# A change to a kernel

A Trainium2 kernel in Tile. Each change is traced through the code before it is run; then its result is given, and at the end why.

## The inputs

From the reference program:

~~~python
kernel_name = 'mk_decoder_preln_d1_seqx_r4_0e5453'
~~~

The reference program's inputs, by name, type and shape:

~~~text
x: float32 [8, 512, 256]
ctx_1024: float32 [8, 512, 256]
L0_attn_W_A: float32 [16, 256]
L0_attn_W_V: float32 [256, 256]
L0_attn_W_O: float32 [256, 256]
L0_attn_b_O: float32 [256]
L0_xattn_WK: float32 [256, 256]
L0_xattn_WV: float32 [256, 256]
L0_xattn_WQ: float32 [256, 256]
L0_ffn_router_w: float32 [256, 16]
L0_ffn_wg_r: float32 [16, 256, 64]
L0_ffn_wu_r: float32 [16, 256, 64]
L0_ffn_wd_r: float32 [16, 64, 256]
L0_ffn_wg_s: float32 [2, 256, 128]
L0_ffn_wu_s: float32 [2, 256, 128]
L0_ffn_wd_s: float32 [2, 128, 256]
~~~

## The kernel

This version passes the check below.

~~~python
from contextlib import ExitStack, nullcontext
import concourse.bass as bass
import concourse.tile as tile
from concourse import mybir
from concourse._compat import with_exitstack
from concourse.masks import make_causal_mask, make_identity
F32 = mybir.dt.float32
I32 = mybir.dt.int32
AF = mybir.ActivationFunctionType
ALU = mybir.AluOpType
AX = mybir.AxisListType
PSUM = bass.MemoryType.PSUM
DRAM = bass.MemoryType.DRAM
P = 128
B, S, D = 8, 512, 256
NT = S // P
KC = D // P
H, HD = 16, 16
NE = 16
MR = 64
NRT = NE * MR // P
NMT = NRT + 2
NSH = 2
GROUPS = ((0, 1, 2, 3, 4, 5, 6), (7,))
MIXED = 5
STAY = (4, 5, 6, 7)
XW = D + 2
FAR = float(1 << 16)
QT = 4
def n_tiles(g):
    n = (len(GROUPS[g]) * S * 2 + NE * (P - 1)) // P
    return -(-n // QT) * QT
EPS = 1e-5
ZW = P + S
HPT = 4
MASKED = -1e30
def merged(*lists):
    at = [((i + 0.5) / len(x), n, i) for n, x in enumerate(lists) for i in range(len(x))]
    return [lists[n][i] for _, n, i in sorted(at)]
def idle(n):
    return [lambda: None] * n
def named(names, steps):
    names = names.split()
    assert len(names) == len(steps)
    return dict(zip(names, steps))
BACK = "c00 c01 s0 c10 c11 s1 p0 p1 t20 sc0 sc1 t21 pt0 sc2 pt1 at0 sc3 at1 pt2 at2 pt3 t30 at3 t31 lg rt rk sd0 sd1 sd2 sd3 sd4 sd5 sd6 sd7"
FRONT = "tr0 tr1 z v0 v1 q0 q1 cv0 cv1 bias"
ORDER = """
c00 c01 s0 c10 c11 s1 +tr0 +tr1 -rk +v0 -h0 p0 p1 -sd0 -sd1 -sd2 +v1 -h1 t20 -sd3 -sd4 -sd5 -sd6 -sd7 +z sc0 sc1 t21 +q0 pt0 sc2 pt1
at0 sc3 at1 ++l0 pt2 +q1 at2 pt3 -d0 t30 at3 ++l1 +cv0 +cv1 +bias t31 lg -d1 rt
"""
ORDER6 = """
c00 c01 s0 c10 c11 s1 +tr0 +tr1 -rk +v0 p0 p1 -sd0 -sd1 -sd2 +v1 t20 -sd3 -sd4 -sd5 -sd6 -sd7 +z sc0 sc1 t21 +q0 pt0 sc2 pt1
at0 sc3 at1 pt2 +q1 at2 pt3 t30 at3 +cv0 +cv1 +bias t31 lg rt
"""
ORDER7 = """
--h0 c00 c01 --h1 -rk s0 c10 c11 s1 --d0 -sd0 -sd1 p0 p1 -sd2 -sd3 -sd4 -sd5 --d1 tab t20 -sd6 -sd7 -h0 sc0 sc1 tab1 t21 -h1 f0 f1 f2 pick pt0 sc2 pt1 -d0 at0 sc3 -d1 turn | at1 k0 k1 k2 k3 pt2 at2 pt3 t30 at3 t31 lg rt
"""
@with_exitstack
def decoder_layer(ctx: ExitStack, tc: tile.TileContext, x, ctxT, waT, wvT, woT, bo, wkT, xwv, wqT, wr, wg, wu, wd, out):
    nc = tc.nc
    const = ctx.enter_context(tc.tile_pool(name="const", bufs=1))
    sb = ctx.enter_context(tc.tile_pool(name="sb", bufs=2))
    small = ctx.enter_context(tc.tile_pool(name="small", bufs=4))
    dram = ctx.enter_context(tc.tile_pool(name="dram", bufs=2, space=DRAM))
    ps = ctx.enter_context(tc.tile_pool(name="ps", bufs=2, space=PSUM))
    st = [dict() for _ in range(B)]
    def load_x(b):
        st[b]["x"] = sb.tile([P, NT, D], F32, tag="x", bufs=4, name=f"x{b}")
        nc.sync.dma_start(out=st[b]["x"], in_=x[b].rearrange("(c p) d -> p c d", p=P))
    def load_ctx(b):
        st[b]["ctxT"] = sb.tile([P, KC, S], F32, tag="ctxT", bufs=1, name=f"ctxT{b}")
        nc.sync.dma_start(out=st[b]["ctxT"], in_=ctxT[b])
    load_x(0)
    ones = const.tile([P, P], F32, name="ones")
    nc.vector.memset(ones, 1.0)
    idle_p = ps.tile([P, 512], F32, tag="mm", bufs=3, name="idle_p")
    for i in range(14):
        nc.tensor.matmul(idle_p[:, :P], ones, ones, start=True, stop=True)
    ident = const.tile([P, P], F32, name="ident")
    make_identity(nc, ident)
    mask = const.tile([P, P], F32, name="mask")
    make_causal_mask(nc, mask, MASKED)
    power = const.tile([P, NT], F32, name="power")
    nc.gpsimd.memset(power, -0.5)
    rank_i = sb.tile([P, NT, NE], I32, tag="h", bufs=3, name="rank_i")
    nc.gpsimd.iota(rank_i, pattern=[[0, NT], [-1, NE]], base=NE, channel_multiplier=0)
    rank = const.tile([P, NT, NE], F32, name="rank")
    nc.vector.tensor_copy(rank, rank_i)
    before = const.tile([P, P], F32, name="before")
    nc.gpsimd.affine_select(out=before, in_=ones, compare_op=ALU.is_gt, fill=0.0, base=0, pattern=[[1, P]], channel_multiplier=-1)
    def counted(name, shape, pattern, channel):
        i = sb.tile(shape, I32, tag="h", bufs=3, name=f"{name}_i")
        nc.gpsimd.iota(i, pattern=pattern, base=0, channel_multiplier=channel)
        f = const.tile(shape, F32, name=name)
        nc.vector.tensor_copy(f, i)
        return f
    tok = counted("tok", [P, max(len(g) for g in GROUPS) * NT], [[S, max(len(g) for g in GROUPS)], [1, NT]], NT)
    expert_no = counted("expert_no", [P, NE], [[1, NE]], 0)
    def load(name, src, shape, tag=None):
        t = sb.tile(shape, F32, tag=tag, name=name) if tag else const.tile(shape, F32, name=name)
        nc.sync.dma_start(out=t, in_=src)
        return t
    wv_sb = const.tile([P, KC, D + H], F32, name="wv_sb")
    wa_sb = wv_sb[:, :, D:]
    nc.sync.dma_start(out=wa_sb, in_=waT)
    nc.sync.dma_start(out=wv_sb[:, :, :D], in_=wvT)
    wq_sb = load("wq_sb", wqT, [P, KC, D], "qT")
    wk_sb = load("wk_sb", wkT, [P, KC, D], "v2")
    load_ctx(0)
    xwv_sb = load("xwv_sb", xwv, [P, KC, D])
    load_x(1)
    wo_sb = load("wo_sb", woT, [P, KC, D])
    bo_sb = load("bo_sb", bo.partition_broadcast(P), [P, 1, D])
    wr_sb = const.tile([P, KC, 32], F32, name="wr_sb")
    nc.gpsimd.memset(wr_sb, 0.0)
    nc.sync.dma_start(out=wr_sb[:, :, :NE], in_=wr)
    wg_sb = load("wg_sb", wg[:, :, NRT * P:], [P, KC, NSH * P])
    wu_sb = load("wu_sb", wu[:, :, NRT * P:], [P, KC, NSH * P])
    wd_sb = load("wd_sb", wd[:, NRT:, :], [P, NSH, D])
    wgu_r = const.tile([P, 2, KC, NE * MR], F32, name="wgu_r")
    wdn_d = dram.tile([NE * MR, D], F32, tag="wdn_d", bufs=1, name="wdn_d")
    def load_experts():
        last = st[0]["T_ins"]
        for n, w in enumerate((wg, wu)):
            with tc.issue_after(last):
                last = nc.sync.dma_start(out=wgu_r[:, n], in_=w[:, :, :NE * MR]).ins
        for o in range(2):
            with tc.issue_after(last):
                last = nc.sync.dma_start(out=wdn_d.rearrange("(t o m) d -> o t m d", o=2, m=MR)[o], in_=wd[o * MR:(o + 1) * MR, :NRT, :].rearrange("m t d -> t m d")).ins
    blank = dram.tile([P, XW], F32, tag="blank", bufs=1, name="blank")
    def load_blank():
        t = sb.tile([P, XW], F32, tag="pr", bufs=2, name="blank_sb")
        nc.gpsimd.memset(t, 0.0)
        nc.gpsimd.memset(t[:, 0:1], FAR)
        nc.sync.dma_start(out=blank, in_=t)
    def put_blanks(g, e, behind):
        xg, n, m = grp[g]["xg"], grp[g]["n"], NE // 4 + (e == 3)
        with tc.issue_after(behind):
            ins = nc.sync.dma_start(
                out=bass.AP(xg.tensor, xg.offset + e * (NE // 4) * (n + P) * XW, [[(n + P) * XW, m], [XW, P], [1, XW]]),
                in_=bass.AP(blank.tensor, blank.offset, [[0, m], [XW, P], [1, XW]]),
            ).ins
        tc.declare_no_dep(ins, group=f"send{g}", reason="rows of different places")
        tc.add_to_no_dep_group(f"send{g}", ins)
    grp = []
    for g, bs in enumerate(GROUPS):
        n = len(bs) * S
        first = const.tile([P, NE], F32, name=f"first{g}")
        nc.vector.tensor_scalar(first, expert_no, float(n + P), float(P), ALU.mult, ALU.add)
        xg = dram.tile([NE * (n + P) + P, XW], F32, tag=f"xg{g}", bufs=1, name=f"xg{g}")
        grp.append({
            "g": g, "n": n, "first": first, "xg": xg,
            "yg": dram.tile([2 * n, D], F32, tag=f"yg{g}", bufs=1, name=f"yg{g}"),
        })
    nc.vector.tensor_scalar_mul(wa_sb, wa_sb, HD ** -0.5)
    qk_sb = const.tile([P, KC, D], F32, name="qk_sb")
    def make_qk():
        for m in range(KC):
            pq = ps.tile([P, 512], F32, tag="mm", bufs=3, name=f"pqk{m}")
            for k in range(KC):
                nc.tensor.matmul(pq[:, :D], wq_sb[:, k, m * P:(m + 1) * P], wk_sb[:, k, :], start=(k == 0), stop=(k == KC - 1))
            nc.scalar.mul(qk_sb[:, m, :], pq[:, :D], D ** -0.5)
    vh = const.tile([P, NT // 2, H, 2 * HD], F32, name="vh")
    half_i = sb.tile([P, 3], I32, tag="h", bufs=3, name="half_i")
    nc.gpsimd.iota(half_i, pattern=[[0, 3]], base=0, channel_multiplier=1)
    for i in range(2):
        nc.vector.tensor_single_scalar(half_i[:, i:i + 1], half_i[:, 2:3], 4 + i, ALU.logical_shift_right)
    half = const.tile([P, 3], F32, name="half")
    nc.vector.tensor_copy(half, half_i)
    own = half[:, 2:3]
    odd, even = half[:, 0:1], half[:, 1:2]
    nc.vector.scalar_tensor_tensor(odd, half[:, 1:2], -2.0, half[:, 0:1], ALU.mult, ALU.add)
    nc.vector.tensor_scalar(even, odd, -1.0, 1.0, ALU.mult, ALU.add)
    def measured(src, c, stats):
        nc.vector.bn_stats(stats["bn"][:, c, :], src[:, c, :])
        nc.vector.bn_aggr(stats["mv"][:, c, :], stats["bn"][:, c, :])
    def new_stats(b, n):
        return {
            "bn": small.tile([P, NT, 6], F32, tag="bn", name=f"bn{n}_{b}"),
            "mv": small.tile([P, NT, 2], F32, tag="mv", name=f"mv{n}_{b}"),
            "rs": small.tile([P, NT], F32, tag="rs", name=f"rs{n}_{b}"),
        }
    def normed(b, src, stats, n, cs, into=None):
        lo, hi = cs[0], cs[-1] + 1
        ve = small.tile([P, NT], F32, tag="ve", name=f"ve{n}_{b}_{lo}")
        nc.vector.tensor_scalar_add(ve[:, lo:hi], stats["mv"][:, lo:hi, 1], EPS)
        st[b].setdefault(("pow", n), []).append(nc.gpsimd.tensor_tensor(stats["rs"][:, lo:hi], ve[:, lo:hi], power[:, lo:hi], ALU.pow).ins)
        got = []
        for c in cs:
            xn = into[:, c, -D:] if into is not None else sb.tile([P, D], F32, tag="xn", bufs=2, name=f"xn{n}_{b}_{c}")
            nc.vector.tensor_scalar(
                xn, src[:, c, :], stats["mv"][:, c, 0:1], stats["rs"][:, c:c + 1], ALU.subtract, ALU.mult
            )
            got.append(xn)
        return got
    def transposed(b, xns, dst, n, cs):
        w = len(cs) * P
        for k in range(KC):
            pt = ps.tile([P, 512], F32, tag="tr", bufs=2, name=f"pt{n}_{b}_{cs[0]}_{k}")
            for i, xn in enumerate(xns):
                nc.tensor.transpose(pt[:, i * P:(i + 1) * P], xn[:, k * P:(k + 1) * P], ident)
            to = dst[:, k, cs[0] * P:cs[0] * P + w]
            if k == 0:
                nc.scalar.copy(to, pt[:, :w])
            else:
                nc.vector.tensor_copy(to, pt[:, :w])
    def ln1(b, cs):
        def f():
            s = st[b]
            if cs[0] == 0:
                s["st1"] = new_stats(b, 1)
                s["xn1"] = sb.tile([P, NT, D], F32, tag="xn1", bufs=1, name=f"xn1_{b}")
            for c in cs:
                measured(s["x"], c, s["st1"])
            normed(b, s["x"], s["st1"], 1, cs, s["xn1"])
        return f
    def steps_front(b):
        s = st[b]
        steps = []
        def tr1(cs):
            def f():
                if cs[0] == 0:
                    s["xnT"] = sb.tile([P, KC, S], F32, tag="xT", bufs=4, name=f"xnT{b}")
                transposed(b, [s["xn1"][:, c, :] for c in cs], s["xnT"], 1, cs)
            return f
        steps += [tr1([0, 1]), tr1([2, 3])]
        def zsoft():
            if b == 0:
                pz = ps.tile([P, 512], F32, tag="mm", bufs=3, name=f"pz{b}")
                for k in range(KC):
                    nc.tensor.matmul(pz[:H, :], wa_sb[:, k, :], s["xnT"][:, k, :], start=(k == 0), stop=(k == KC - 1))
                z = pz[:H, :].rearrange("h (i t) -> h i t", t=P)
            else:
                pz = ps.tile([P, 512], F32, tag="tr", bufs=2, name=f"pz{b}")
                for i in range(NT):
                    nc.tensor.transpose(pz[:H, i * P:(i + 1) * P], s["z"][:, i, :], ident)
                z = pz[:H, :].rearrange("h (i t) -> h i t", t=P)[:, :, ::-1]
            nm = small.tile([H, 1], F32, tag="znm", name=f"znm{b}")
            nc.vector.tensor_reduce(nm, pz[:H, :], AX.X, ALU.max, negate=True)
            zp = sb.tile([H, ZW], F32, tag="pr", bufs=2, name=f"zp{b}")
            nc.gpsimd.memset(zp[:, :P], 0.0)
            zs = small.tile([H, 1], F32, tag="zs", name=f"zs{b}")
            nc.scalar.activation(zp[:, P:].rearrange("h (i t) -> h i t", t=P), z, AF.Exp, bias=nm, accum_out=zs)
            zr = small.tile([H, 1], F32, tag="zr", name=f"zr{b}")
            nc.vector.reciprocal(zr, zs)
            s["zp_ins"] = nc.vector.tensor_scalar_mul(zp[:, P:], zp[:, P:], zr).ins
            zd = dram.tile([H, ZW], F32, tag="zd", name=f"zd{b}")
            nc.sync.dma_start(out=zd, in_=zp)
            s["T"] = []
            for q in range(H // HPT):
                t = sb.tile([P, HPT, S], F32, tag="T", bufs=4, name=f"T{b}_{q}")
                src = bass.AP(zd.tensor, zd.offset + q * HPT * ZW + 1, [[1, P], [ZW, HPT], [1, S]])
                s["T_ins"] = nc.sync.dma_start(out=t, in_=src).ins
                s["T"].append(t)
            if 2 <= b < 6:
                for g in range(2):
                    put_blanks(g, b - 2, s["T_ins"])
        steps.append(zsoft)
        def values(jp):
            def f():
                xr = sb.tile([P, KC, 2, P], F32, tag="h", bufs=3, name=f"xr{b}_{jp}")
                pair = s["xnT"][:, :, 2 * jp * P:2 * (jp + 1) * P]
                nc.scalar.copy(xr, pair.rearrange("p k (i t) -> p k i t", t=P)[:, :, :, ::-1])
                w = D if b == 0 else D + H
                if jp == 0 and b > 0:
                    s["z"] = small.tile([P, NT, H], F32, tag="z", bufs=1, name=f"z{b}")
                for i in range(2):
                    pv = ps.tile([P, 512], F32, tag="mm", bufs=3, name=f"pv{b}_{jp}_{i}")
                    for k in range(KC):
                        nc.tensor.matmul(pv[:, :w], xr[:, k, i, :], wv_sb[:, k, :w], start=(k == 0), stop=(k == KC - 1))
                    if b > 0:
                        nc.vector.tensor_copy(s["z"][:, 2 * jp + i, :], pv[:, D:w])
                    src = pv[:, :D].rearrange("p (h o d) -> p h o d", o=2, d=HD)
                    nc.scalar.copy(vh[:, jp, 0::2, i * HD:(i + 1) * HD], src[:, :, 0])
                    nc.vector.tensor_copy(vh[:, jp, 1::2, (1 - i) * HD:(2 - i) * HD], src[:, :, 1])
            return f
        steps += [values(0), values(1)]
        def queries(m):
            def f():
                if m == 0:
                    s["qT"] = sb.tile([P, KC, S], F32, tag="qT", name=f"qT{b}")
                pq = ps.tile([P, 512], F32, tag="mm", bufs=3, name=f"pq{b}_{m}")
                for k in range(KC):
                    nc.tensor.matmul(pq, qk_sb[:, k, m * P:(m + 1) * P], s["ctxT"][:, k, :], start=(k == 0), stop=(k == KC - 1))
                nc.scalar.copy(s["qT"][:, m, :], pq)
            return f
        def context_values(jp):
            def f():
                if jp == 0:
                    s["v2"] = sb.tile([P, NT, D], F32, tag="v2", name=f"v2_{b}")
                pv = ps.tile([P, 2, D], F32, tag="mm", bufs=3, name=f"pv2_{b}_{jp}")
                for i in range(2):
                    j = 2 * jp + i
                    for k in range(KC):
                        nc.tensor.matmul(pv[:, i, :], s["ctxT"][:, k, j * P:(j + 1) * P], xwv_sb[:, k, :], start=(k == 0), stop=(k == KC - 1))
                nc.scalar.copy(s["v2"][:, 2 * jp:2 * jp + 2, :], pv)
                if jp == 1 and b + 1 < B:
                    load_ctx(b + 1)
            return f
        def bias():
            nc.gpsimd.tensor_tensor(s["x"], s["x"], bo_sb.to_broadcast([P, NT, D]), ALU.add)
        steps += [queries(0), queries(1), context_values(0), context_values(1), bias]
        return named(FRONT, steps)
    def loaded(G, last, engine, ap, most):
        with tc.issue_after(G[last]) if last in G else nullcontext():
            return nc.values_load_multi_w_load_instructions(
                ap, [engine], min_val=0, max_val=most, skip_runtime_bounds_check_because="one-hot sums of constants and counts of rows, bounded by them")[1]
    def steps_back(b):
        s = st[b]
        steps = []
        def conv(hh, jp):
            def f():
                if hh == 0 and jp == 0:
                    s["oT"] = sb.tile([P, KC, S], F32, tag="oT", bufs=1, name=f"oT{b}")
                if jp == 0:
                    s["pc"] = [ps.tile([P, 512], F32, tag="mm", bufs=3, name=f"pc{b}_{hh}_{o}") for o in range(2)]
                for o in range(2):
                    for g in range(4):
                        h = 8 * hh + 2 * g + o
                        nc.tensor.matmul(
                            s["pc"][o][32 * g:32 * g + 32, 2 * jp * P:],
                            vh[:, jp, h, :],
                            s["T"][h // HPT][:, h % HPT, :S - 2 * jp * P],
                            start=(jp == 0),
                            stop=(jp == NT // 2 - 1),
                        )
            return f
        def summed(hh):
            def f():
                (pe, po), to = s["pc"], s["oT"][:, hh, :]
                late, moved = (sb.tile([P, S - P], F32, tag="h", bufs=3, name=f"late{b}_{hh}_{i}") for i in range(2))
                nc.scalar.mul(to, pe, even)
                nc.scalar.mul(late, po[:, :S - P], even)
                nc.vector.scalar_tensor_tensor(late, pe[:, :S - P], odd, late, ALU.mult, ALU.add)
                nc.vector.scalar_tensor_tensor(to, po, odd, to, ALU.mult, ALU.add)
                nc.vector.stream_shuffle(moved, late, [*range(HD, 2 * HD), *range(HD)])
                nc.vector.tensor_tensor(to[:, P:], to[:, P:], moved, ALU.add)
            return f
        for hh in range(2):
            steps += [conv(hh, 0), conv(hh, 1), summed(hh)]
        def proj(cp):
            def f():
                if cp == 0:
                    s["st2"] = new_stats(b, 2)
                    s["kT"] = sb.tile([P, KC, S], F32, tag="xT", bufs=4, name=f"kT{b}")
                po = ps.tile([P, 2, D], F32, tag="mm", bufs=3, name=f"po{b}_{cp}")
                for i in range(2):
                    c = 2 * cp + i
                    for k in range(KC):
                        nc.tensor.matmul(po[:, i, :], s["oT"][:, k, c * P:(c + 1) * P], wo_sb[:, k, :], start=(k == 0), stop=(k == KC - 1))
                xs = s["x"][:, 2 * cp:2 * cp + 2, :]
                nc.vector.tensor_tensor(xs, po, xs, ALU.add)
                for c in (2 * cp, 2 * cp + 1):
                    measured(s["x"], c, s["st2"])
                s["xn2", cp] = normed(b, s["x"], s["st2"], 2, [2 * cp, 2 * cp + 1])
            return f
        def tr2(cp):
            def f():
                transposed(b, s["xn2", cp], s["kT"], 2, [2 * cp, 2 * cp + 1])
            return f
        def scores(i):
            def f():
                w = (i + 1) * P
                pc = ps.tile([P, 512], F32, tag="mm", bufs=3, name=f"psc{b}_{i}")
                for k in range(KC):
                    nc.tensor.matmul(pc[:, :w], s["qT"][:, k, i * P:w], s["kT"][:, k, :w], start=(k == 0), stop=(k == KC - 1))
                nc.vector.tensor_tensor(pc[:, w - P:w], pc[:, w - P:w], mask, ALU.add)
                nm = small.tile([P, 1], F32, tag="nm", name=f"nm{b}_{i}")
                nc.vector.tensor_reduce(nm, pc[:, :w], AX.X, ALU.max, negate=True)
                pr = sb.tile([P, ZW], F32, tag="pr", bufs=2, name=f"pr{b}_{i}")
                sm = small.tile([P, 1], F32, tag="sm", name=f"sm{b}_{i}")
                nc.scalar.activation(pr[:, :w], pc[:, :w], AF.Exp, bias=nm, accum_out=sm)
                ri = small.tile([P, 1], F32, tag="ri", name=f"ri{b}_{i}")
                nc.vector.reciprocal(ri, sm)
                s["pr", i], s["ri", i] = pr, ri
            return f
        def probsT(i):
            def f():
                w = (i + 1) * P
                pt = ps.tile([P, 512], F32, tag="tr", bufs=2, name=f"ppt{b}_{i}")
                for j in range(i + 1):
                    nc.tensor.transpose(pt[:, j * P:(j + 1) * P], s["pr", i][:, j * P:(j + 1) * P], ident)
                s["pT", i] = sb.tile([P, S], F32, tag="pT", name=f"pT{b}_{i}")
                if i % 2 == 0:
                    nc.vector.tensor_copy(s["pT", i][:, :w], pt[:, :w])
                else:
                    nc.scalar.copy(s["pT", i][:, :w], pt[:, :w])
            return f
        def attend(i):
            def f():
                pa = ps.tile([P, 512], F32, tag="mm", bufs=3, name=f"pa{b}_{i}")
                for j in range(i + 1):
                    nc.tensor.matmul(pa[:, :D], s["pT", i][:, j * P:(j + 1) * P], s["v2"][:, j, :], start=(j == 0), stop=(j == i))
                xs = s["x"][:, i, :]
                nc.vector.scalar_tensor_tensor(xs, pa[:, :D], s["ri", i], xs, ALU.mult, ALU.add)
                if i == 0:
                    s["st3"] = new_stats(b, 3)
                    s["row"] = [sb.tile([P, NT, XW], F32, tag="row", bufs=2, name=f"row{b}_{r}") for r in range(2)]
                    s["x2T"] = sb.tile([P, KC, S], F32, tag="xT", bufs=4, name=f"x2T{b}")
                measured(s["x"], i, s["st3"])
                if i % 2 == 1:
                    s["xn3", i // 2] = normed(b, s["x"], s["st3"], 3, [i - 1, i], s["row"][0])
                    nc.gpsimd.tensor_copy(s["row"][1][:, i - 1:i + 1, 2:], s["row"][0][:, i - 1:i + 1, 2:])
            return f
        def tr3(cp):
            def f():
                transposed(b, s["xn3", cp], s["x2T"], 3, [2 * cp, 2 * cp + 1])
            return f
        steps += [proj(0), proj(1), tr2(0), scores(0), scores(1), tr2(1), probsT(0), scores(2), probsT(1), attend(0), scores(3),
                  attend(1), probsT(2), attend(2), probsT(3), tr3(0), attend(3), tr3(1)]
        def logits():
            pl = ps.tile([P, 512], F32, tag="mm", bufs=3, name=f"pl{b}")
            for k in range(KC):
                for c in range(NT):
                    nc.tensor.matmul(pl[32 * c:32 * c + 32, :P], wr_sb[:, k, :], s["x2T"][:, k, c * P:(c + 1) * P], start=(k == 0), stop=(k == KC - 1))
            s["lT"] = sb.tile([P, P], F32, tag="xn", bufs=2, name=f"lT{b}")
            nc.scalar.copy(s["lT"], pl[:, :P])
        def router():
            pl = ps.tile([P, 512], F32, tag="tr", bufs=2, name=f"plt{b}")
            nc.tensor.transpose(pl[:, :P], s["lT"], ident)
            pl3 = pl[:, :P].rearrange("p (c e) -> p c e", e=32)[:, :, :NE]
            n = [0]
            def new(shape):
                n[0] += 1
                return small.tile(shape, F32, tag=f"r{n[0]}", bufs=1, name=f"r{n[0]}_{b}")
            def wide(t):
                return t.unsqueeze(2).to_broadcast([P, NT, NE])
            tt, red = nc.vector.tensor_tensor, nc.vector.tensor_reduce
            lm, sh, e, su, rc, pb = new([P, NT]), new([P, NT, NE]), new([P, NT, NE]), new([P, NT]), new([P, NT]), new([P, NT, NE])
            red(lm, pl3, AX.X, ALU.max)
            tt(sh, pl3, wide(lm), ALU.subtract)
            nc.scalar.activation(e, sh, AF.Exp)
            red(su, e, AX.X, ALU.add)
            nc.vector.reciprocal(rc, su)
            tt(pb, e, wide(rc), ALU.mult)
            one, top = [], []
            left = pb
            for r in range(2):
                mx, eq, fi, oh = new([P, NT]), new([P, NT, NE]), new([P, NT]), new([P, NT, NE])
                red(mx, left, AX.X, ALU.max)
                tt(eq, left, wide(mx), ALU.is_equal)
                tt(eq, eq, rank, ALU.mult)
                red(fi, eq, AX.X, ALU.max)
                tt(oh, eq, wide(fi), ALU.is_equal)
                one.append(oh)
                top.append(mx)
                if r == 0:
                    left = new([P, NT, NE])
                    nc.vector.scalar_tensor_tensor(left, oh, -2.0, pb, ALU.mult, ALU.add)
            ts = new([P, NT])
            tt(ts, top[0], top[1], ALU.add)
            nc.vector.tensor_scalar_add(ts, ts, 1e-9)
            tr = new([P, NT])
            nc.vector.reciprocal(tr, ts)
            for r in range(2):
                tt(s["row"][r][:, :, 1], top[r], tr, ALU.mult)
            s["oh"] = one
        def ranked():
            g, bi = where[b]
            G = grp[g]
            tt, red = nc.vector.tensor_tensor, nc.vector.tensor_reduce
            both = small.tile([P, NT, NE], F32, tag="both", bufs=1, name=f"both{b}")
            tt(both, s["oh"][0], s["oh"][1], ALU.add)
            pk = ps.tile([P, 2, NT, NE], F32, tag="tr", bufs=2, name=f"pk{b}")
            nc.tensor.matmul(pk[:, 0], before, both, start=True, stop=True)
            nc.tensor.matmul(pk[:, 1], ones, both, start=True, stop=True)
            run = small.tile([P, NT + 1, NE], F32, tag="run", bufs=2, name=f"run{b}")
            nc.vector.tensor_copy(run[:, 0], G["first"] if bi == 0 else G["run"][:, NT])
            for c in range(NT):
                tt(run[:, c + 1], run[:, c], pk[:, 1, c], ALU.add)
            G["run"] = run
            at = small.tile([P, NT, NE], F32, tag="at", bufs=1, name=f"at{b}")
            tt(at, pk[:, 0], run[:, :NT], ALU.add)
            place = small.tile([P, 2, NT], I32, tag="place", bufs=2, name=f"place{b}")
            for r in range(2):
                hit = small.tile([P, NT, NE], F32, tag="hit", bufs=2, name=f"hit{b}_{r}")
                tt(hit, s["oh"][r], at, ALU.mult)
                spot = small.tile([P, NT], F32, tag="spot", bufs=2, name=f"spot{b}_{r}")
                red(spot, hit, AX.X, ALU.add)
                behind = nc.vector.tensor_copy(place[:, r], spot).ins
                with tc.issue_after(behind):
                    nc.vector.tensor_scalar_add(s["row"][r][:, :, 0], tok[:, bi * NT:(bi + 1) * NT], float(r * G["n"]))
            s["place"] = place
        def send(r, c):
            def f():
                g, bi = where[b]
                later = st[b + 1].get(("pow", 2)) if b + 1 < B else None
                if later is not None:
                    pin = later[0 if (r, c) < (0, 2) else 1]
                else:
                    pin = grp[0].get("put_ins")
                with tc.issue_after(pin) if pin is not None else nullcontext():
                    ins = nc.gpsimd.indirect_dma_start(
                        out=grp[g]["xg"][:, :],
                        out_offset=bass.IndirectOffsetOnAxis(ap=s["place"][:, r, c:c + 1], axis=0),
                        in_=s["row"][r][:, c, :],
                        in_offset=None,
                    ).ins
                if (bi, c, r) != (0, 0, 0):
                    tc.declare_no_dep(ins, group=f"send{g}", reason="rows of different places")
                tc.add_to_no_dep_group(f"send{g}", ins)
            return f
        steps += [logits, router, ranked, *[send(r, c) for r in range(2) for c in range(NT)]]
        return named(BACK, steps)
    def steps_shared(b):
        s = st[b]
        steps = []
        def hidden(mt):
            def f():
                pg = ps.tile([P, 512], F32, tag="gu", bufs=3, name=f"pg{b}_{mt}")
                pu = ps.tile([P, 512], F32, tag="gu", bufs=3, name=f"pu{b}_{mt}")
                for w, p in ((wg_sb, pg), (wu_sb, pu)):
                    for k in range(KC):
                        nc.tensor.matmul(p, w[:, k, mt * P:(mt + 1) * P], s["x2T"][:, k, :], start=(k == 0), stop=(k == KC - 1))
                h = sb.tile([P, S], F32, tag="h", bufs=3, name=f"h{b}_{mt}")
                nc.scalar.activation(h, pg, AF.Tanh, scale=0.5)
                nc.vector.scalar_tensor_tensor(h, h, 1.0, pg, ALU.add, ALU.mult)
                nc.vector.scalar_tensor_tensor(h, h, 0.5, pu, ALU.mult, ALU.mult)
                s["h", mt] = h
            return f
        steps += [hidden(mt) for mt in range(NSH)]
        def down(cp):
            def f():
                pd = ps.tile([P, 2, D], F32, tag="gu", bufs=3, name=f"pd{b}_{cp}")
                for i in range(2):
                    c = 2 * cp + i
                    for mt in range(NSH):
                        nc.tensor.matmul(pd[:, i, :], s["h", mt][:, c * P:(c + 1) * P], wd_sb[:, mt, :], start=(mt == 0), stop=(mt == NSH - 1))
                xs = s["x"][:, 2 * cp:2 * cp + 2, :]
                nc.vector.tensor_tensor(xs, pd, xs, ALU.add)
                if cp == 1 and b not in STAY:
                    s["kept"] = dram.tile([P, NT, D], F32, tag="kept", bufs=B, name=f"kept{b}")
                    nc.scalar.dma_start(out=s["kept"], in_=s["x"])
            return f
        steps += [down(cp) for cp in range(2)]
        return named("h0 h1 d0 d1", steps)
    def tiled(g):
        G = grp[g]
        T = n_tiles(g)
        tt = nc.vector.tensor_tensor
        def new(n, shape=(P, NE), dt=F32):
            return small.tile(list(shape), dt, tag=n, bufs=1, name=f"{n}_{g}")
        def per_tile(n, of, dt=F32):
            w, out = new("held"), new(n, (P, 1), dt)
            tt(w, here, of, ALU.mult)
            nc.vector.tensor_reduce(out, w, AX.X, ALU.add)
            return out
        n = new("count")
        tt(n, G["run"][:, NT], G["first"], ALU.subtract)
        whole = new("whole", dt=I32)
        nc.vector.tensor_scalar_add(whole, n, float(P - 1))
        nc.vector.tensor_single_scalar(whole, whole, 7, ALU.logical_shift_right)
        tl = new("tl")
        nc.vector.tensor_copy(tl, whole)
        end = new("end")
        nc.vector.tensor_tensor_scan(end, ones[:, :NE], tl, 0.0, ALU.mult, ALU.add)
        begin = new("begin")
        tt(begin, end, tl, ALU.subtract)
        here = new("here")
        nc.vector.tensor_scalar(here, begin, own, None, ALU.is_le)
        nc.vector.scalar_tensor_tensor(here, end, own, here, ALU.is_gt, ALU.mult)
        past = new("past")
        nc.vector.tensor_scalar(past, begin, own, -float(P), ALU.subtract, ALU.mult)
        ex = per_tile("ex", expert_no)
        row = new("row")
        tt(row, past, G["first"], ALU.add)
        fit = new("fit")
        nc.vector.scalar_tensor_tensor(fit, G["run"][:, NT], -float(P), row, ALU.add, ALU.min)
        last = new("last", (P, 1))
        nc.vector.tensor_reduce(last, here, AX.X, ALU.add)
        nc.vector.tensor_scalar(last, last, -float(NE * (G["n"] + P)), float(NE * (G["n"] + P)), ALU.mult, ALU.add)
        row0 = per_tile("row0", fit)
        tt(row0, row0, last, ALU.add)
        G["table"] = row0, ex
        tt(row, row, fit, ALU.subtract)
        G["had"] = per_tile("had", row)
    def tabled(g):
        G = grp[g]
        T = n_tiles(g)
        pt = ps.tile([P, 512], F32, tag="tr", bufs=2, name=f"ptab{g}")
        for i, a in enumerate(G["table"]):
            nc.tensor.transpose(pt[:1, i * P:(i + 1) * P], a, ident)
        G["row0"] = const.tile([1, T], I32, name=f"row0_{g}")
        nc.vector.tensor_copy(G["row0"], pt[:1, :T])
        had = small.tile([P, T], F32, tag="hit", bufs=2, name=f"had_of{g}")
        nc.vector.tensor_scalar_mul(had, ident[:, :T], G["had"])
        nc.tensor.matmul(pt[:, 2 * P:2 * P + T], ones, had, start=True, stop=True)
        G["far"] = const.tile([P, T], F32, name=f"far{g}")
        nc.vector.tensor_scalar(G["far"], pt[:, 2 * P:2 * P + T], own, FAR, ALU.is_gt, ALU.mult)
        G["col"] = const.tile([1, T], I32, name=f"col{g}")
        nc.vector.tensor_scalar_mul(G["col"], pt[:1, P:P + T], float(MR))
    def steps_routed(g):
        G = grp[g]
        steps = []
        def fetch(q):
            def f():
                xs = sb.tile([P, QT, XW], F32, tag="T" if g else "xs", bufs=4 if g else 3, name=f"xs{g}_{q}")
                r0s = loaded(G, "sp", mybir.EngineType.SP, G["row0"][:, q * QT:(q + 1) * QT], NE * (G["n"] + P))
                for i, r0 in enumerate(r0s):
                    G["sp"] = nc.sync.dma_start(out=xs[:, i, :], in_=G["xg"][bass.ds(r0, P), :]).ins
                G["xs", q] = xs
            return f
        def pick(q):
            def f():
                wgu = sb.tile([P, QT, 2, KC, MR], F32, tag="wgu", bufs=2, name=f"wgu{g}_{q}")
                es = loaded(G, "act", mybir.EngineType.Activation, G["col"][:, q * QT:(q + 1) * QT], (NE - 1) * MR)
                for i, e in enumerate(es):
                    G["act"] = nc.scalar.copy(wgu[:, i], wgu_r[:, :, :, bass.ds(e, MR)]).ins
                wdn = sb.tile([P, QT // 2, D], F32, tag="wdn", bufs=3, name=f"wdn{g}_{q}")
                for eng, name, engine, i0, cols in (
                    (nc.scalar, "act", None, 2, es[2:]),
                    (nc.sync, "sp", mybir.EngineType.SP, 0, G["col"][:, q * QT:q * QT + 2]),
                ):
                    if engine is not None:
                        cols = loaded(G, name, engine, cols, (NE - 1) * MR)
                    for i, e in enumerate(cols):
                        G[name] = eng.dma_start(out=wdn[i * MR:(i + 1) * MR, i0 // 2, :], in_=wdn_d[bass.ds(e, MR), :]).ins
                G["wgu", q], G["wdn", q] = wgu, wdn
            return f
        def turn(q):
            def f():
                xs = G["xs", q]
                G["to", q] = small.tile([P, QT], I32, tag="to", bufs=8, name=f"to{g}_{q}")
                nc.vector.tensor_tensor(G["to", q], xs[:, :, 0], G["far"][:, q * QT:(q + 1) * QT], ALU.max)
                G["w", q] = small.tile([P, QT], F32, tag="w", bufs=8, name=f"w{g}_{q}")
                nc.vector.tensor_copy(G["w", q], xs[:, :, 1])
                xT = sb.tile([P, KC, QT, P], F32, tag="xsT", name=f"xsT{g}_{q}")
                for k in range(KC):
                    pt = ps.tile([P, 512], F32, tag="tr", bufs=2, name=f"pxt{g}_{q}_{k}")
                    for i in range(QT):
                        nc.tensor.transpose(pt[:, i * P:(i + 1) * P], xs[:, i, 2 + k * P:2 + (k + 1) * P], ident)
                    to = xT[:, k].rearrange("p i t -> p (i t)")
                    if k == 0:
                        nc.scalar.copy(to, pt)
                    else:
                        nc.vector.tensor_copy(to, pt)
                G["xT", q] = xT
            return f
        def hidden(q):
            def f():
                wgu, xT = G["wgu", q], G["xT", q]
                p = ps.tile([P, 2, QT // 2, P], F32, tag="gu", bufs=3, name=f"pgu{g}_{q}")
                for n in range(2):
                    for j in range(QT // 2):
                        for k in range(KC):
                            for o in range(2):
                                i = 2 * j + o
                                nc.tensor.matmul(p[o * MR:(o + 1) * MR, n, j, :], wgu[:, i, n, k, :], xT[:, k, i, :], start=(k == 0), stop=(k == KC - 1))
                h = sb.tile([P, QT // 2, P], F32, tag="rh", bufs=2, name=f"rh{g}_{q}")
                nc.scalar.activation(h, p[:, 0], AF.Tanh, scale=0.5)
                nc.vector.scalar_tensor_tensor(h, h, 1.0, p[:, 0], ALU.add, ALU.mult)
                G["h_ins", q] = nc.vector.scalar_tensor_tensor(h, h, 0.5, p[:, 1], ALU.mult, ALU.mult).ins
                G["h", q] = h
            return f
        def down(q):
            def f():
                h, wdn = G["h", q], G["wdn", q]
                tag = "mm" if g or q >= MIXED else "gu"
                py = [ps.tile([P, QT // 2, D], F32, tag=tag, bufs=3, name=f"py{g}_{q}_{o}") for o in range(2)]
                for j in range(QT // 2):
                    for o in range(2):
                        nc.tensor.matmul(py[o][:, j, :], h[o * MR:(o + 1) * MR, j, :], wdn[o * MR:(o + 1) * MR, j, :], start=True, stop=True)
                if g == 0:
                    y = [sb.tile([P, D], F32, tag="y", bufs=8, name=f"y{g}_{q}_{i}") for i in range(QT)]
                else:
                    y = sb.tile([P, QT, D], F32, tag="xT", bufs=4, name=f"y{g}_{q}")
                    y = [y[:, i, :] for i in range(QT)]
                for o in range(2):
                    for j in range(QT // 2):
                        i = 2 * j + o
                        w = G["w", q][:, i:i + 1]
                        if j == 0:
                            nc.scalar.mul(y[i], py[o][:, j, :], w)
                        else:
                            nc.vector.tensor_scalar_mul(y[i], py[o][:, j, :], w)
                G["y", q] = y
            return f
        def put(q, n):
            def f():
                o, j = divmod(n, 2)
                i = 2 * j + o
                ins = nc.gpsimd.indirect_dma_start(
                    out=G["yg"][:, :],
                    out_offset=bass.IndirectOffsetOnAxis(ap=G["to", q][:, i:i + 1], axis=0),
                    in_=G["y", q][i],
                    in_offset=None,
                    bounds_check=2 * G["n"] - 1,
                    oob_is_err=False,
                ).ins
                if (q, n) != (0, 0):
                    tc.declare_no_dep(ins, group=f"take{g}", reason="rows of different tokens")
                tc.add_to_no_dep_group(f"take{g}", ins)
                G["put_ins"] = ins
            return f
        nq = n_tiles(g) // QT
        first = [lambda: tiled(g), lambda: tabled(g), *[fetch(q) for q in range(3)], pick(0), turn(0)]
        quads = []
        for q in range(nq + 2):
            x = [pick(q + 1), turn(q + 1)] if q + 1 < nq else []
            x += [put(q - 2, 2)] if q > 1 else []
            x += [hidden(q)] if q < nq else []
            x += [put(q - 2, 3)] if q > 1 else []
            x += [down(q - 1)] if 0 < q <= nq else []
            x += [fetch(q + 3)] if q + 3 < nq else []
            x += [put(q - 1, 0), put(q - 1, 1)] if 0 < q <= nq else []
            quads.append(x)
        return first, quads
    def steps_join(g):
        G = grp[g]
        steps = []
        def keep(bi):
            def f():
                b = GROUPS[g][bi]
                if bi < 2:
                    x = sb.tile([P, NT, D], F32, tag=("xn1", "ctxT")[bi], bufs=1, name=f"xj{b}")
                else:
                    if bi == 2:
                        G["xj"] = sb.tile([P, 2, NT, D], F32, tag="T", bufs=4, name="xj")
                    x = G["xj"][:, bi - 2]
                nc.sync.dma_start(out=x, in_=st[b]["kept"])
                G["xj", bi] = x
            return f
        def take(bi):
            def f():
                y = []
                for r in range(2):
                    tag, bufs = (("qT", 2), ("v2", 2), ("row", 2))[GROUPS[g][bi] % 3]
                    y.append(sb.tile([P, NT, D], F32, tag=tag, bufs=bufs, name=f"yj{GROUPS[g][bi]}_{r}"))
                    rows = r * G["n"] + bi * S
                    nc.sync.dma_start(out=y[r], in_=G["yg"][rows:rows + S, :].rearrange("(p c) d -> p c d", c=NT))
                G["yj", bi] = y
            return f
        def join(bi):
            def f():
                b = GROUPS[g][bi]
                x, y = st[b]["x"] if b in STAY else G["xj", bi], G["yj", bi]
                with tc.issue_after(grp[1]["h_ins", min(bi + 4, n_tiles(1) // QT - 1)]) if g == 0 else nullcontext():
                    for r in range(2):
                        nc.vector.tensor_tensor(x, x, y[r], ALU.add)
                (nc.scalar if bi > 1 or g else nc.sync).dma_start(out=out[b].rearrange("(c p) d -> p c d", p=P), in_=x)
            return f
        n = len(GROUPS[g])
        return [keep(bi) for bi in range(n) if GROUPS[g][bi] not in STAY], [take(bi) for bi in range(n)], [join(bi) for bi in range(n)]
    where = {b: (g, i) for g, bs in enumerate(GROUPS) for i, b in enumerate(bs)}
    first, quads = steps_routed(0)
    first1, quads1 = steps_routed(1)
    ln = [[ln1(b, [0, 1]), ln1(b, [2, 3])] for b in range(B)]
    fronts, backs = [steps_front(b) for b in range(B)], [steps_back(b) for b in range(B)]
    shared = [steps_shared(b) for b in range(B)]
    for f in ln[0]:
        f()
    for n in FRONT.split():
        if n == "q0":
            make_qk()
        fronts[0][n]()
    with tc.issue_after(st[0]["zp_ins"]):
        for f in ln[1]:
            f()
    keeps, takes, joins = steps_join(0)
    def iteration(b):
        x = dict(backs[b])
        if b > 0:
            x |= {f"-{n}": f for n, f in [*shared[b - 1].items(), *backs[b - 1].items()]}
        if b > 1:
            x |= {f"--{n}": f for n, f in shared[b - 2].items()}
        if b + 1 < B:
            x |= {f"+{n}": f for n, f in fronts[b + 1].items()}
        if b + 2 < B:
            x |= named("++l0 ++l1", ln[b + 2])
        if b == B - 1:
            x |= {"tab": first[0], "tab1": first[1], "f0": first[2], "f1": first[3], "f2": first[4], "pick": first[5], "turn": first[6]}
            x |= {f"k{i}": f for i, f in enumerate(keeps)}
        order = ORDER6 if b == B - 2 else ORDER7 if b == B - 1 else ORDER
        return [[x[n] for n in part.split() if n in x] for part in order.split("|")]
    def flat(x):
        return [f for y in x for f in y]
    for b in range(B - 1):
        if b + 2 < B:
            load_x(b + 2)
        for f in iteration(b)[0]:
            f()
        if b == 0:
            load_blank()
        if b == 1:
            load_experts()
    head, attention = iteration(B - 1)
    for f in head:
        f()
    n = MIXED
    for f in merged(attention, flat(quads[:n])):
        f()
    late = list(shared[B - 1].values())
    last = backs[B - 1]
    sorting = [last["rk"], first1[0], first1[1]]
    for i in range(8):
        sorting += [last[f"sd{i}"], *idle(1)]
    sorting += idle(7) + first1[2:-1]
    for f in merged(flat(quads[n:]), sorting + idle(1)):
        f()
    first1[-1]()
    tail = merged(flat(quads1), idle(30) + late)
    done, taken = 0, []
    for f in tail:
        f()
        if ("h_ins", 3) in grp[1]:
            for f in takes[:3 if done == 0 else 0]:
                if f not in taken:
                    taken.append(f)
                    f()
        while done < len(joins) and ("h_ins", min(done + 4, n_tiles(1) // QT - 1)) in grp[1]:
            joins[done]()
            if done + 3 < len(takes):
                takes[done + 3]()
            done += 1
    keeps, takes, joins = steps_join(1)
    for f in [*takes, *joins]:
        f()
_OUTS = [((B, S, D), "float32")]
def _laid_out(i):
    import numpy as np
    def rows(a):
        return a.reshape(-1, P, a.shape[-1]).transpose(1, 0, 2)
    def experts(r, s):
        return rows(np.concatenate([r.transpose(1, 0, 2).reshape(D, -1), s.transpose(1, 0, 2).reshape(D, -1)], axis=1))
    ctxT = i["ctx_1024"].reshape(B, S, KC, P).transpose(0, 3, 2, 1)
    return {
        "x": i["x"],
        "ctxT": ctxT,
        "waT": rows(i["L0_attn_W_A"].T),
        "wvT": rows(i["L0_attn_W_V"].T),
        "woT": rows(i["L0_attn_W_O"].T),
        "bo": i["L0_attn_b_O"].reshape(1, D),
        "wkT": rows(i["L0_xattn_WK"].T),
        "xwv": rows(i["L0_xattn_WV"]),
        "wqT": rows(i["L0_xattn_WQ"].T),
        "wr": rows(i["L0_ffn_router_w"]),
        "wg": experts(i["L0_ffn_wg_r"], i["L0_ffn_wg_s"]),
        "wu": experts(i["L0_ffn_wu_r"], i["L0_ffn_wu_s"]),
        "wd": rows(np.concatenate([i["L0_ffn_wd_r"].reshape(-1, D), i["L0_ffn_wd_s"].reshape(-1, D)], axis=0)),
    }
def kernel(**inputs):
    import numpy as _np
    import concourse.bacc as _bacc
    import concourse.tile as _tile
    from concourse import mybir as _mybir
    from concourse.bass_utils import run_bass_kernel_spmd as _run
    nc = _bacc.Bacc("TRN2", target_bir_lowering=False, num_devices=1)
    arrays, args = {}, []
    for name, a in _laid_out({k: _np.asarray(v) for k, v in inputs.items()}).items():
        a = _np.ascontiguousarray(a)
        arrays[f"in_{name}_dram"] = a
        args.append(nc.dram_tensor(f"in_{name}_dram", a.shape, _mybir.dt.from_np(a.dtype), kind="ExternalInput").ap())
    for i, (shape, dtype) in enumerate(_OUTS):
        dt = _mybir.dt.from_np(_np.dtype(dtype))
        args.append(nc.dram_tensor(f"out_{i}_dram", shape, dt, kind="ExternalOutput").ap())
    with _tile.TileContext(nc) as tc:
        decoder_layer(tc, *args)
    r = _run(nc, [arrays], core_ids=[0])
    return r.results[0]["out_0_dram"]
~~~

## The check

Each version is built for the chip and then run in the instruction-level simulator with its race detector on. The run must end, and the outputs must be finite and agree with the reference within bounds. A version can fail by a data race, a semaphore race, a deadlock, NaN or inf, wrong values, a read of memory that it has not written, or a refusal by the build. The simulator fills memory that was never written with NaN and refuses most reads of bytes that still belong to an earlier tile. Tile gives a tile its slot at its first write; tiles of one tag take their slots in the order in which the code first writes them, while other ready work may be reordered; a deadlock over slots is found when the kernel is built.

## Change 1, to the kernel above

~~~diff
--- before.py
+++ after.py
@@ -22,7 +22,7 @@
 NMT = NRT + 2
 NSH = 2
 GROUPS = ((0, 1, 2, 3, 4, 5, 6), (7,))
-MIXED = 5
+MIXED = 8
 STAY = (4, 5, 6, 7)
 XW = D + 2
 FAR = float(1 << 16)
@@ -151,7 +151,7 @@
         xg = dram.tile([NE * (n + P) + P, XW], F32, tag=f"xg{g}", bufs=1, name=f"xg{g}")
         grp.append({
             "g": g, "n": n, "first": first, "xg": xg,
-            "yg": dram.tile([2 * n, D], F32, tag=f"yg{g}", bufs=1, name=f"yg{g}"),
+            "yg": dram.tile([2 * n, D] if g == 0 else [NE * (n + P) + P, D], F32, tag=f"yg{g}", bufs=1, name=f"yg{g}"),
         })
     nc.vector.tensor_scalar_mul(wa_sb, wa_sb, HD ** -0.5)
     qk_sb = const.tile([P, KC, D], F32, name="qk_sb")
@@ -621,8 +621,9 @@
         def turn(q):
             def f():
                 xs = G["xs", q]
-                G["to", q] = small.tile([P, QT], I32, tag="to", bufs=8, name=f"to{g}_{q}")
-                nc.vector.tensor_tensor(G["to", q], xs[:, :, 0], G["far"][:, q * QT:(q + 1) * QT], ALU.max)
+                if g == 0:
+                    G["to", q] = small.tile([P, QT], I32, tag="to", bufs=8, name=f"to{g}_{q}")
+                    nc.vector.tensor_tensor(G["to", q], xs[:, :, 0], G["far"][:, q * QT:(q + 1) * QT], ALU.max)
                 G["w", q] = small.tile([P, QT], F32, tag="w", bufs=8, name=f"w{g}_{q}")
                 nc.vector.tensor_copy(G["w", q], xs[:, :, 1])
                 xT = sb.tile([P, KC, QT, P], F32, tag="xsT", name=f"xsT{g}_{q}")
@@ -661,7 +662,7 @@
                 for j in range(QT // 2):
                     for o in range(2):
                         nc.tensor.matmul(py[o][:, j, :], h[o * MR:(o + 1) * MR, j, :], wdn[o * MR:(o + 1) * MR, j, :], start=True, stop=True)
-                if g == 0:
+                if g == 0 and (q < MIXED or q % 2 == 0):
                     y = [sb.tile([P, D], F32, tag="y", bufs=8, name=f"y{g}_{q}_{i}") for i in range(QT)]
                 else:
                     y = sb.tile([P, QT, D], F32, tag="xT", bufs=4, name=f"y{g}_{q}")
@@ -678,6 +679,10 @@
             return f
         def put(q, n):
             def f():
+                if g == 1:
+                    if n == 1:
+                        store(q)
+                    return
                 o, j = divmod(n, 2)
                 i = 2 * j + o
                 ins = nc.gpsimd.indirect_dma_start(
@@ -693,6 +698,13 @@
                 tc.add_to_no_dep_group(f"take{g}", ins)
                 G["put_ins"] = ins
             return f
+        def store(q):
+            r0s = loaded(G, "act", mybir.EngineType.Activation, G["row0"][:, q * QT:(q + 1) * QT], NE * (G["n"] + P))
+            for i, r0 in enumerate(r0s):
+                G["act"] = ins = nc.scalar.dma_start(out=G["yg"][bass.ds(r0, P), :], in_=G["y", q][i]).ins
+                if (q, i) != (0, 0):
+                    tc.declare_no_dep(ins, group=f"take{g}", reason="the same rows or different ones")
+                tc.add_to_no_dep_group(f"take{g}", ins)
         nq = n_tiles(g) // QT
         first = [lambda: tiled(g), lambda: tabled(g), *[fetch(q) for q in range(3)], pick(0), turn(0)]
         quads = []
@@ -813,9 +825,19 @@
             if done + 3 < len(takes):
                 takes[done + 3]()
             done += 1
-    keeps, takes, joins = steps_join(1)
-    for f in [*takes, *joins]:
-        f()
+    x = st[B - 1]["x"]
+    y = [sb.tile([P, NT, D], F32, tag="qT", bufs=2, name=f"yl{r}") for r in range(2)]
+    for c in range(NT):
+        for r in range(2):
+            nc.gpsimd.indirect_dma_start(
+                out=y[r][:, c, :],
+                out_offset=None,
+                in_=grp[1]["yg"][:, :],
+                in_offset=bass.IndirectOffsetOnAxis(ap=st[B - 1]["place"][:, r, c:c + 1], axis=0),
+            )
+        for r in range(2):
+            nc.vector.tensor_tensor(x[:, c, :], x[:, c, :], y[r][:, c, :], ALU.add)
+        nc.sync.dma_start(out=out[B - 1, c * P:(c + 1) * P], in_=x[:, c, :])
 _OUTS = [((B, S, D), "float32")]
 def _laid_out(i):
     import numpy as np
~~~

### Trace

1. The diff, in order.
- `MIXED` goes from 5 to 8. This moves the split of `quads` between attention and sorting, and the PSUM tag (`gu` or `mm`) of `py0_5` to `py0_7`.
- `yg1` grows from 1024 rows to 16·(512+128)+128 = 10368 rows of DRAM.
- `turn` makes `to` only for group 0.
- `down` puts group 0's odd quads with q ≥ 8 under `sb` tag `xT` instead of `y`.
- `put` for group 1 becomes `store(q)` at n == 1.
- `store` loads four `row0` values on Activation and issues four plain DMAs of 128 rows each into `yg1`, declared free of mutual dependence in group `take1`.
- The tail replaces `steps_join(1)` by indirect gathers from `yg1` through `place7`, adds on VectorE, and four output DMAs.

2. `MIXED`. Group 0 has (7·512·2+16·127)//128 = 71 tiles, rounded to 72, so nq = 18 and `quads` has 20 entries. The attention merge takes entries 0 to 7: hidden 0..7 and down 0..6. Do three `gu` banks hold one `pgu` and two `py`? Each is 512 fp32, one bank. First trip: `pgu0`, `pgu1`, then `py0_0` and `py0_1`, freed by the reads into h and y. Trip 7: `pgu7`, then `py6`. `down(7)` sits in entry 8 and still takes `gu`, while `down(8)` takes `mm`. `late`, the other user of `gu`, runs only in the final merge. No instruction in these chains waits on a later tile of the tag, so this closes.

3. Tag `xT`, four slots. A [128, 4, 256] y tile is 4096 bytes per partition, equal to [128, 2, 512]. In order come `kT7`, `x2T7`, `y0_9`, `y0_11`, `y0_13`, `y0_15`, `y0_17`, then `y1_0` to `y1_5`. `x2T7` stays until `late` runs `hidden`, leaving three slots to rotate. Can `y0_15` wait for ever? Each group 0 tile is freed by its four puts, which are traced before the down two quads later. Each `y1` tile is freed by its store, traced in the quad of its own down. `x2T7`'s readers need `gu` banks and `h` slots, not a later `xT` tile. No cycle is found.

4. Registers on Activation. `loaded(G, "act", ...)` comes after `G["act"]`, the last user of the previous values, and `store` updates `G["act"]` at each DMA. `pick` uses `es` for copies and for two DMAs before the next `loaded`. The chain therefore keeps each later register load of a group behind its predecessor's last traced user. `row0_1` has 24 columns, and the last slice is 20:24. The largest start is 10240, and 10240+128 = 10368 ends exactly at `yg1`'s end. ScalarE's queue can issue a DMA, and both sides are F32, so no cast arises.

5. Are all gathered rows written? `place` for token (p, c) is the row to which `send` wrote `row[r][:, c, :]` in `xg1`. `fetch` reads 128 rows at `row0`, and `store` writes the result at the same `row0`. An expert with 70 rows has one tile starting at first−58, covering first..first+69. One with 150 rows has tiles at first and first+22, reaching first+149. Every place falls in some tile, so the gather meets no NaN. The weight in column 1 has already been multiplied into y.

6. The tail's other accesses. `place` has two slots, and `place7` is the last tile of its tag. `yl0` and `yl1` take `qT` slots after `yj0`, `yj3` and `yj6`, which belong to joins already traced, because `tail` reaches `("h_ins", 5)` and all seven joins run. `x` of batch 7 receives `late`'s down first. The layout c·128+p matches `out[B - 1, c * P:(c + 1) * P]`. The gathers are outside the no-dependence declaration, so they depend on the stores. The values close correctly.

7. Do two stores ever hit the same rows? In `tiled`, a tile that no expert holds gets `last` = 1·10240, while its `row0` sum is 0, so every unheld tile has `row0` = 10240. Group 1 has 1024 entries and (1024+2032)//128 = 23 tiles at most; `n_tiles(1)` is 24. At about 64 entries per expert, most experts need one tile, giving some 16 to 19 held tiles and 5 to 8 unheld ones. Then `store(5)`, with tiles 20 to 23, issues four DMAs all writing rows 10240..10367. Experts with more than 128 entries add overlaps, such as first+22..first+127.

8. What orders those four DMAs? `tc.declare_no_dep(ins, group=f"take{g}", reason="the same rows or different ones")` removes the edge for every one but the first, and the reason text itself admits equal rows. The four read slices of one y tile and write one DRAM range, and no wait stands between them. The Trainium skill's page on DMA says two DMAs through the same engine or queue are not ordered, because a later descriptor may finish writing before an earlier one; the completion semaphore is the only ordering. Issue from one ACT queue therefore does not close this.

9. Did the earlier version have the same overlap? There, `G["to", q]` took the max with `far`, so rows below `had` went to 65536 and were dropped by `bounds_check`. Blank rows carried `FAR` in column 0 and were dropped too. Every surviving row had a different destination row, so that declaration of no dependence held. The new stores bypass both masks.

10. Do the values suffer? Blank rows have x = 0 and weight 0, so every write is 0. Overlapped real rows hold the same input, expert and weight, so either order leaves the same bytes. The result is right; the exposure is only the race detector. The printed lines do not show whether it honours the declaration or treats equal-queue writes as ordered.

11. Weighing. Space, slots, registers, gather indices and values close. What remains is overlapping, unordered DRAM writes in `store`, present on essentially every schedule given the unheld tiles, with the former masks gone. The forecast is a data race on `yg1`, with real doubt because the writes carry equal bytes and are declared.

Verdict before the run: it fails with a data race (chance of passing: 45 in 100).

### Result

The version failed with a data race.

~~~text
RaceCondition: Single-core race (core 0)
WRITE(yg1_150) without proper synchronization with prior op WRITE(yg1_150) that updates DMAHW5_49 to 608, but this WRITE only waited on DMAHW5_49 >= 592. Both are SDMA packets (numbered per (queue, engine) ring, over the whole run, in the order their producers registered them): prior is packets on HWDGE queue of Activation (qActDynamicHW) engines 0,1,2,3,4,5,6,7,8,9,10,11,12,13,14,15 (#66 on engine 0); current is packets on HWDGE queue of Activation (qActDynamicHW) engines 0,1,2,3,4,5,6,7,8,9,10,11,12,13,14,15 (#67 on engine 0): the two DMAs spray these bytes over their engines differently (or [cut]
Prior Instruction I-6499 : ACT DMACopy wait:S[DVE_49]>=1238 out=[dt.float32@yg1_150_set:R[Activation_tmp_9450][[256, 128], [1, 256]], R64[Activation_bcreg1_lo:Activation_bcreg1_hi]] in=[dt.float32@y1_3_6483_set+512:[[1024, 128], [1, 256]], R64[Activation_bcreg1_lo:Activation_bcreg1_hi]] queue=qActDynamicHW mode=Copy oob_is_err=True cce_op=AluOpType.bypass single_packet=False ant_dge_precooked=True  update:S[DMAHW5_49]+=16
Current Instruction I-6500 : ACT DMACopy wait:S[DVE_49]>=1241 out=[dt.float32@yg1_150_set:R[Activation_tmp_9454][[256, 128], [1, 256]], R64[Activation_bcreg1_lo:Activation_bcreg1_hi]] in=[dt.float32@y1_3_6483_set+768:[[1024, 128], [1, 256]], R64[Activation_bcreg1_lo:Activation_bcreg1_hi]] queue=qActDynamicHW mode=Copy oob_is_err=True cce_op=AluOpType.bypass single_packet=False ant_dge_precooked=True  update:S[DMAHW6_49]+=16
~~~

## Trying a fix

Steps 7 and 8 found it: I-6499 and I-6500 store `y1_3` at +512 and +768, hence tiles 14 and 15, into shared `yg1` rows; I-6500 waited on `DMAHW5_49` only to 592, not 608. The repair tried here restores the edges `declare_no_dep` removed. The message is cut.

~~~diff
--- before.py
+++ after.py
@@ -702,8 +702,5 @@
             r0s = loaded(G, "act", mybir.EngineType.Activation, G["row0"][:, q * QT:(q + 1) * QT], NE * (G["n"] + P))
             for i, r0 in enumerate(r0s):
-                G["act"] = ins = nc.scalar.dma_start(out=G["yg"][bass.ds(r0, P), :], in_=G["y", q][i]).ins
-                if (q, i) != (0, 0):
-                    tc.declare_no_dep(ins, group=f"take{g}", reason="the same rows or different ones")
-                tc.add_to_no_dep_group(f"take{g}", ins)
+                G["act"] = nc.scalar.dma_start(out=G["yg"][bass.ds(r0, P), :], in_=G["y", q][i]).ins
         nq = n_tiles(g) // QT
         first = [lambda: tiled(g), lambda: tabled(g), *[fetch(q) for q in range(3)], pick(0), turn(0)]
~~~

Without the declaration, Tile should treat each register-placed store as a possible overlap and make it wait for the preceding store's full semaphore count, across quads too. The waits point backward only, so the `xT` rotation still closes. No tile or register is added. The remaining risks are that Tile does not order writes at unknown offsets, or that the gathers or last adds, which the race may have kept from running, hide another fault. Chance of passing: 86 in 100.

The patched version passed the check.

The run confirms that ordering the stores removes the race, and that the gathers and last adds pass; the patched version was not run on a chip. The patch cures the fault but adds more order than needed: stores to disjoint rows of `yg1` now wait for one another as well. It gives up that overlap and keeps the plain stores and the gathers. Which overlap tiles 14 and 15 had stays unprinted.

## Why change 1 failed

The deciding rule is the one on the Trainium skill's DMA page: one queue does not order two DMAs' writes, so writes to shared rows need a wait on the earlier completion count.

Before the change, `far`, the blank rows' `FAR` and `bounds_check` dropped the duplicates. By the code a chip would likely still get right values, since overlapping rows carry the same input, expert and weight, or zeros; this was not run there.

The trace in hindsight. Steps 7 and 8 decided it: overlapping `row0` ranges, and no order between two DMAs on one queue.

Step 7's "some 16 to 19 held tiles" was a guess from an average of 64. Its leading example, `store(5)`, is not the reported pair, which lies in `store(3)`; its remark that "Experts with more than 128 entries add overlaps" may fit that pair better. Step 2's "`late`, the other user of `gu`" leaves out group 1's `hidden`, which takes that tag in the same final merge; its conclusion stands.

The failing run settles step 10's doubt for this pair: neither the declaration nor the shared queue satisfies the race detector. Two DMAs over exactly equal rows, as step 7 expects of `store(5)`, would not be ordered either: even within one ring a later packet's write is not ordered after an earlier packet's write. The patched version's pass agrees with the row and gather reasoning of steps 5 and 6, but with the stores ordered it does not test the claim that either order leaves equal bytes.

To carry over. When masked scatters become plain block stores at computed row starts, check whether two blocks can cover the same rows (slid-back last tiles, a shared dummy row); neither a no-dependence declaration nor a shared DMA queue orders those writes.
